# A change to a kernel

A Trainium2 kernel in raw Bass. Each change is traced through the code before it is run; then its result is given, and at the end why.

## The inputs

From the reference program:

~~~python
kernel_name = 'mk_gnn_preln_d2_gnn_r64_13ce04'
~~~

The reference program's inputs, by name, type and shape:

~~~text
x: float32 [50000, 256]
src: int32 [12500]
dst: int32 [12500]
edge_attr_64: float32 [12500, 64]
edge_weight: float32 [12500]
L0_gnn_weight: float32 [256, 256]
L1_gnn_Wq: float32 [256, 256]
L1_gnn_Wk: float32 [256, 256]
L1_gnn_Wv: float32 [256, 256]
L1_gnn_W1: float32 [64, 256]
L1_gnn_b1: float32 [256]
L1_gnn_W2: float32 [256, 8]
L1_gnn_b2: float32 [8]
L1_gnn_Wo: float32 [256, 256]
L1_gnn_bo: float32 [256]
~~~

## The kernel

This version passes the check below. Parts that the changes do not touch are left out, as marked.

~~~python
import concourse.bass as bass
import numpy as np
from concourse import mybir
from contextlib import ExitStack
N, E, D, H, FE = 50000, 12500, 256, 8, 64
HD = D // H
P = 128
J = 7
T = -(-E // P)
G = T // J
EP = T * P
GE = J * P
NC = D // P
GH = G * H
EPS = 1e-5
BIG = 1e30
PAD_DST = 65535
SKIP = 1000000.0
QUADS = [list(range(a, min(a + 4, T))) for a in range(0, T, 4)]
NQ = len(QUADS)
NP = T // 2
OCTS = [list(range(a, min(a + 8, T))) for a in range(0, T, 8)]
NO = len(OCTS)
XQ = 4
BR = 6
NB = 3
NROW = N // P
NU = NROW // BR
TAIL = N - NROW * P
def pairs_of(q):
    return [t // 2 for t in QUADS[q] if t % 2 == 0]
def pairs_to(q):
    return 0 if q < 0 else QUADS[q][-1] // 2 + 1
def tiles_to(q):
    return 0 if q < 0 else QUADS[q][-1] + 1
A_UNITS = (1, 0, 1, 0, 1)
B_UNITS = (("pool",), ("pool", "pool"), ("pool", "dve"), ("pool", "pool"))
def bulk_plan():
    plan = {}
    u = 0
    for q in range(NQ):
        for _ in range(A_UNITS[q % len(A_UNITS)]):
            plan.setdefault(("A", q), []).append((u, "dve"))
            u += 1
    for q in range(NQ):
        for e in B_UNITS[q % len(B_UNITS)]:
            if u < NU:
                plan.setdefault(("B", q), []).append((u, e))
                u += 1
    while u < NU:
        plan.setdefault(("S", 0), []).append((u, "pool"))
        u += 1
    return plan
V_BUBBLE = ((4, 1), (6, 1), (8,))
V_EXP = 8
V_SM = sum(sum(v) for v in V_BUBBLE)
PLAN = bulk_plan()
BY = {u: e for v in PLAN.values() for u, e in v}
NTH = {u: sum(1 for w in range(u) if BY[w] == BY[u]) for u in range(NU)}
def gnn_program(nc, x, dst, src, wgt, eattr, W, Wq, Wk, Wv, W1, b1, W2, b2, Wo, bo, out):
    f32 = mybir.dt.float32
    bf16 = mybir.dt.bfloat16
    i32 = mybir.dt.int32
    ALU = mybir.AluOpType
    ACT = mybir.ActivationFunctionType
    AX = mybir.AxisListType.X
    x1_d = nc.dram_tensor("x1_rows", (EP, D), f32, kind="Internal").ap()
    bias_d = nc.dram_tensor("bias_rows", (H, EP), f32, kind="Internal").ap()
    cont_d = nc.dram_tensor("cont", (EP + 1,), f32, kind="Internal").ap()
    ctx = ExitStack()
    with ctx:
        def sb(name, shape, dt=f32):
            return ctx.enter_context(nc.sbuf_tensor(name, shape, dt))
        def sem(name):
            return ctx.enter_context(nc.semaphore(name))
        def sems(name, n):
            return [sem(f"{name}_{i}") for i in range(n)]
        store = sb("store", [P, T * D])
        xr = sb("x_ring", [P, XQ * 4 * D])
        bulk = [sb(f"bulk{i}", [P, BR * D]) for i in range(NB)]
        tailb = sb("bulk_tail", [TAIL, D])
        Wsb, Wqsb, Wksb, Wvsb, Wosb = (sb(n, [P, NC, D]) for n in ("W_sb", "Wq_sb", "Wk_sb", "Wv_sb", "Wo_sb"))
        W1sb = sb("W1_sb", [P, D])
        W2sb = sb("W2_sb", [P, NC, 32])
        b1c = sb("b1_col", [P, NC])
        b2c = sb("b2_col", [P, 1])
        biasT = [sb(f"biasT{i}", [P, 2 * P]) for i in range(2)]
        bob = sb("bo_all", [P, D])
        bo3 = sb("bo_parts", [65, D], bf16)
        ones3 = sb("ones_parts", [65, P], bf16)
        ident = sb("ident", [P, P])
        identb = sb("ident_b", [T, T], bf16)
        contb = sb("cont_b", [T, P], bf16)
        endb = sb("end_b", [T, P], bf16)
        ones = sb("ones", [P, 1])
        iota1 = sb("iota1", [P, P])
        iotap = sb("iota_p", [P, 1])
        epsc = sb("eps", [P, 1])
        fcol = sb("first_col", [T, 1])
        key_step = sb("key_step", [T, P + 1])
        scol = sb("src_col", [P, T])
        wcol = sb("wgt_col", [P, T])
        sg_i = sb("src_gather", [P, T], i32)
        out_i = sb("out_scatter", [P, T], i32)
        slot_i = sb("slot_gather", [P, T], i32)
        patch_i = sb("patch_gather", [T, 1], i32)
        pm = sb("match", [P, T])
        taub = sb("tau", [P, T])
        skipc = sb("skip", [P, T])
        sc = sb("scores", [P, T, H])
        st6 = sb("st6", [P, 8, 6])
        mv = sb("mv", [P, 2, 8, 2])
        sd = sb("sd", [P, 2, 8])
        rs = sb("rs", [P, 2, 8])
        nm = sb("nm", [P, 2, 8])
        bo_r = sb("bo_rest", [P, D])
        bo_p = sb("bo_part", [P, D], bf16)
        flg = [sb(f"flags{i}", [P, 4 * P]) for i in range(2)]
        aT = [sb(f"aT{i}", [P, NC, 4 * P]) for i in range(2)]
        R = sb("stage", [P, 8960])
        col = sb("col", [GH, 4])
        carry = sb("carry", [GH, 2])
        hm = [R[:, i * D:(i + 1) * D] for i in range(8)]
# ... lines 124 to 142 left out
        S = [R[:, 3072 + i * 256:3328 + i * 256] for i in range(2)]
# ... lines 144 to 152 left out
        def slot(t):
            return store[:, t * D:(t + 1) * D]
        def region(p):
            return store[:, 2 * p * D:2 * (p + 1) * D]
        def hT(p):
            return region(p).rearrange("p (c e) -> p c e", c=NC)
        def xrow(t):
            a = (t // 4 % XQ) * 4 + t % 4
            return xr[:, a * D:(a + 1) * D]
        def xpair(p):
            a = (p // 2 % XQ) * 4 + p % 2 * 2
            return xr[:, a * D:(a + 2) * D]
        def xquad(q):
            a = q % XQ * 4
            return xr[:, a * D:(a + len(QUADS[q])) * D].rearrange("p (j d) -> p j d", d=D)
        def x1_rows(q):
            return x1_d.rearrange("(t p) d -> p t d", p=P)[:, QUADS[q][0]:QUADS[q][-1] + 1, :]
        bank = [ctx.enter_context(nc.psum_tensor(f"bank{i}", [P, 512], f32)) for i in range(8)]
        s_src, s_idx, s_w, s_wB, s_bo = (sem(n) for n in ("src_rows_in", "index_rows_in", "weights_in", "weights_late_in", "bo_in"))
# ... lines 172 to 177 left out
        st_x = sems("x1_stored", XQ)
        st_bias, s_bias = sems("bias_stored", 2), sem("bias_in")
        ef_in, sb_in = sems("ef_in", 2), sems("src_bcast_in", 2)
        var, sdr, rsr = sem("var_ready"), sem("sd_ready"), sem("rstd_ready")
        hr, hw, tA, fl, flc, sca, wA, x1r = (sem(n) for n in (
            "h_ready", "message_ready", "messages_in_psum", "flags_in_psum", "flags_ready", "scanned",
            "layer0_in_psum", "x1_ready"))
        abv, ky, km = sem("above_ready"), sem("keys_in_psum"), sem("keys_matched")
        eTp, eTs, hdp, hds, bps, bev = (sem(n) for n in (
            "eT_in_psum", "eT_ready", "hid_in_psum", "hid_ready", "bias_in_psum", "bias_ready"))
        s_slot, s_pt, s_pst = sem("slots_ready"), sem("patch_in"), sem("patch_stored")
        hs, hx, tS, cS, eP, sS, spP, cD, kP, qP, cQ, pr, rd = (sem(n) for n in (
            "hsrc_ready", "hdst_ready", "hsrcT_in_psum", "hsrcT_ready", "ends_in_psum", "spread_ready",
            "hdstT_in_psum", "hdstT_ready", "k_in_psum", "q_in_psum", "q_ready", "qk_ready", "score_ready"))
        s_flag, x_sb, x_ps, s_sm, pe_sm, act_sm, al_ps, s_al = (sem(n) for n in (
            "flags_loaded", "scores_ready", "scoresT_in_psum", "dve_softmax", "pe_softmax", "act_softmax",
            "pe_answer", "alpha_ready"))
        vP, vS, wv, tC, scc, fl2, flc2, wo, o4 = (sem(n) for n in (
            "v_in_psum", "v_ready", "weighted_v", "weighted_in_psum", "attn_scanned", "flags2_in_psum",
            "flags2_ready", "wo_in_psum", "out_rows_ready"))
        s_sc = sem("rows_scattered")
        bld, bst = sems("bulk_loaded", NB), sems("bulk_stored", NB)
        badd = {"pool": sem("bulk_added_pool"), "dve": sem("bulk_added_dve")}
        s_tail, s_tail2, s_tail3 = sem("tail_loaded"), sem("tail_added"), sem("tail_stored")
        def need(eng, s, value):
            if value > 0:
                eng.wait_ge(s, value)
        xb = x[0:NROW * P, :].rearrange("(p n) d -> p (n d)", p=P)
        ob = out[0:NROW * P, :].rearrange("(p n) d -> p (n d)", p=P)
        def load_unit(sp, u):
            if u < NU:
                need(sp, bst[u % NB], 16 * (u // NB))
                sp.dma_start(bulk[u % NB][:, :], xb[:, u * BR * D:(u + 1) * BR * D]).then_inc(bld[u % NB], 16)
        def store_unit(sp, u):
            sp.wait_ge(badd[BY[u]], NTH[u] + 1)
            sp.dma_start(ob[:, u * BR * D:(u + 1) * BR * D], bulk[u % NB][:, :]).then_inc(bst[u % NB], 16)
        def bulk_turns(sp, step):
            for u, _ in PLAN.get(step, []):
                load_unit(sp, u + NB - 1)
                store_unit(sp, u)
        def bulk_adds(eng, engine, name, step):
            for u, e in PLAN.get(step, []):
                if e == name:
                    eng.wait_ge(bld[u % NB], 16 * (u // NB + 1))
                    v = bulk[u % NB][:, :].rearrange("p (r d) -> p r d", d=D)
                    engine.tensor_tensor(v, v, bob[:, None, :].to_broadcast([P, BR, D]), ALU.add).then_inc(badd[name], 1)
        block = ctx.enter_context(nc.Block())
        @block.sync
        def _(sp):
            sp.dma_start(src_i, src.rearrange("(t p) -> t p", p=P)).then_inc(s_src, 16)
            sp.dma_start(dst_i, dst[0:EP].rearrange("(t p) -> t p", p=P)).then_inc(s_idx, 16)
            sp.dma_start(nxt_i, dst[1:EP + 1].rearrange("(t p) -> t p", p=P)).then_inc(s_idx, 16)
            sp.dma_start(w_r, wgt.rearrange("(t p) -> t p", p=P)).then_inc(s_idx, 16)
            sp.dma_start(W1sb[0:FE, :], W1).then_inc(s_w, 16)
            sp.dma_start(W1sb[FE:P, :], W1).then_inc(s_w, 16)
            sp.wait_ge(pdve, 1)
            sp.dma_start(W2sb[:, :, 0:H], W2.rearrange("(c p) n -> p c n", p=P)).then_inc(s_w, 16)
            sp.dma_start(b1c[:, :], b1.rearrange("(c p) -> p c", p=P), allow_slow_non_contiguous=True).then_inc(s_w, 16)
            for k in range(4):
                sp.dma_start(b2c[32 * k:32 * k + H, :], b2.rearrange("(n o) -> n o", o=1),
                             allow_slow_non_contiguous=True).then_inc(s_w, 16)
            sp.dma_start(Wsb[:, :, :], W.rearrange("(c p) n -> p c n", p=P)).then_inc(s_w, 16)
            sp.dma_start(bob[:, :], bo[None, :].to_broadcast([P, D])).then_inc(s_bo, 16)
            def load_ef(o):
                if o < NO:
                    n = len(OCTS[o])
                    need(sp, eTp, o - 1)
                    sp.dma_start(ef[o % 2][:, 0:n * FE].rearrange("p (j f) -> p j f", f=FE),
                                 eattr.rearrange("(t p) f -> p t f", p=P)[:, 8 * o:8 * o + n, :]).then_inc(ef_in[o % 2], 16)
            def load_src(q):
                if q < NQ:
                    n = len(QUADS[q]) * P
                    need(sp, abv, q - 1)
                    if q == 0:
                        sp.wait_ge(s_cols, 1)
                    sp.dma_start(sbc[q % 2][:, 0:n],
                                 src[4 * q * P:4 * q * P + n][None, :].to_broadcast([T, n])).then_inc(sb_in[q % 2], 16)
            load_ef(0)
            load_ef(1)
            for u in range(NB - 1):
                load_unit(sp, u)
            sp.wait_ge(s_rows, 1)
            sp.dma_start(cont_d[1:EP + 1].rearrange("(t p) -> t p", p=P), w_eq).then_inc(s_cont_d, 16)
            sp.dma_start(cont_d[0:1].rearrange("(a b) -> a b", a=1), w_zero).then_inc(s_cont_d, 16)
            sp.wait_ge(s_cont_d, 32)
            load_src(0)
            load_src(1)
            for m, sbuf in ((Wq, Wqsb), (Wk, Wksb), (Wv, Wvsb), (Wo, Wosb)):
                sp.dma_start(sbuf[:, :, :], m.rearrange("(c p) n -> p c n", p=P)).then_inc(s_wB, 16)
            def store_bias(o):
                n = len(OCTS[o]) // 4
                sp.wait_ge(bev, o + 1)
                for k in range(4):
                    r, half = k // 2, k % 2
                    rows = bias_d.rearrange("n (i r e) -> n r i e", r=2, e=P)[:, r, 4 * o + half * n:4 * o + half * n + max(n, 1), :]
                    if n or half == 0:
                        w = max(n, 1) * P
                        sp.dma_start(rows, biasT[o % 2][32 * k:32 * k + H, 0:w]
                                     .rearrange("n (i e) -> n i e", e=P)).then_inc(st_bias[o % 2], 16)
            def store_x1(q):
                sp.wait_ge(x1r, pairs_to(q))
                sp.dma_start(x1_rows(q), xquad(q)).then_inc(st_x[q % XQ], 16)
            for q in range(NQ + 1):
                if q < NQ:
                    load_src(q + 2)
                    if q % 2 == 0:
                        load_ef(q // 2 + 2)
                if q >= 1:
                    store_x1(q - 1)
                if q % 2 == 0 and q > 0:
                    store_bias(q // 2 - 1)
                bulk_turns(sp, ("A", q))
            def load_x1(q):
                if q < NQ:
                    need(sp, spP, pairs_to(q - XQ))
                    sp.dma_start(xquad(q), x1_rows(q)).then_inc(x1_in[q % 4], 16)
            store_bias(NO - 1)
            sp.wait_ge(s_pt, 16)
            sp.dma_start(x1_d.rearrange("(t p) d -> p t d", p=P)[P - 1:P, :, :].rearrange("o t d -> (o t) d"),
                         patch).then_inc(s_pst, 16)
            sp.wait_ge(s_pst, 16)
            for q in range(3):
                load_x1(q)
            for q in range(NQ):
                load_x1(q + 3)
                bulk_turns(sp, ("B", q))
                if q == 1:
                    sp.wait_ge(bps, NO)
                    sp.wait_ge(km, NP)
                    for k, flags in enumerate((f_cont, f_next)):
                        sp.dma_start(flags, cont_d[k:EP + k].rearrange("(g e) -> g e", g=G)[:, None, :]
                                     .to_broadcast([G, H, GE])).then_inc(s_flag, 16)
                    for i in range(2):
                        sp.wait_ge(st_bias[i], 16 * sum(4 if len(OCTS[o]) > 2 else 2 for o in range(i, NO, 2)))
                    sp.dma_start(bias_all, bias_d.rearrange("n (g e) -> g n e", g=G)).then_inc(s_bias, 16)
            bulk_turns(sp, ("S", 0))
            sp.dma_start(tailb[:, :], x[NROW * P:N, :]).then_inc(s_tail, 16)
            sp.wait_ge(s_tail2, 1)
            sp.dma_start(out[NROW * P:N, :], tailb[:, :]).then_inc(s_tail3, 16)
            sp.wait_ge(spP, NP)
            for q in range(NQ):
                if q == XQ - 1:
                    sp.wait_ge(s_al, 1)
                need(sp, o4, pairs_to(q - XQ))
                sp.dma_start(xquad(q), x1_rows(q)).then_inc(xc_in[q % 4], 16)
        @block.gpsimd
        def _(pool):
            nc.gpsimd.memset(ident[:, :], 0.0).then_inc(s_cst, 1)
            nc.gpsimd.memset(diff, 0.0).then_inc(s_cst, 1)
            nc.gpsimd.iota(iota_i, pattern=[[1, P]], base=1, channel_multiplier=0).then_inc(s_cst, 1)
            nc.gpsimd.iota(iotap_i, pattern=[[0, 1]], base=0, channel_multiplier=1).then_inc(s_cst, 1)
            pool.wait_ge(s_cst, 4)
            nc.gpsimd.affine_select(out=ident[:, :], in_=ident[:, :], compare_op=ALU.not_equal, fill=1.0, base=0,
                                    pattern=[[-1, P]], channel_multiplier=1).then_inc(s_cst2, 1)
            nc.gpsimd.affine_select(out=diff, in_=diff, compare_op=ALU.not_equal, fill=1.0, base=0,
                                    pattern=[[-1, T]], channel_multiplier=1).then_inc(s_cst2, 1)
            pool.wait_ge(s_cst2, 2)
            nc.gpsimd.affine_select(out=diff, in_=diff, compare_op=ALU.not_equal, fill=-1.0, base=1,
                                    pattern=[[-1, T]], channel_multiplier=1).then_inc(s_cst2, 1)
            def gather_src(q):
                if q < NQ:
                    need(pool, xs_in[q % 4], 64 * (q // 4))
                    for t in QUADS[q]:
                        pool.indirect_dma_start(slot(t), None, x, bass.IndirectOffsetOnAxis(
                            ap=sg_i[:, t:t + 1], axis=0)).then_inc(xs_in[q % 4], 16)
            def gather_dst(q):
                if q < NQ:
                    need(pool, st_x[q % XQ], 16 * (q // XQ))
                    for t in QUADS[q]:
                        pool.indirect_dma_start(xrow(t), None, x, bass.IndirectOffsetOnAxis(
                            ap=out_i[:, t:t + 1], axis=0), bounds_check=N - 1,
                            oob_is_err=False).then_inc(xd_in[q % 4], 16)
            def overlay(q):
                if q < NQ:
                    need(pool, ov_in[q % 4], 64 * (q // 4))
                    for t in QUADS[q]:
                        pool.indirect_dma_start(slot(t), None, x1_d, bass.IndirectOffsetOnAxis(
                            ap=slot_i[:, t:t + 1], axis=0), bounds_check=EP - 1,
                            oob_is_err=False).then_inc(ov_in[q % 4], 16)
            pool.wait_ge(s_sg, 1)
            gather_src(0)
            gather_src(1)
            pool.wait_ge(s_cols, 1)
            gather_dst(0)
            gather_src(2)
            gather_dst(1)
            pool.wait_ge(s_bo, 16)
            for q in range(NQ):
                gather_src(q + 3)
                gather_dst(q + 2)
            for i in range(XQ):
                pool.wait_ge(st_x[i], 16 * len(range(i, NQ, XQ)))
            pool.wait_ge(s_patch_i, 1)
            pool.indirect_dma_start(patch, None, x1_d, bass.IndirectOffsetOnAxis(
                ap=patch_i[:, 0:1], axis=0)).then_inc(s_pt, 16)
            pool.wait_ge(s_pst, 16)
            pool.wait_ge(s_slot, 1)
            overlay(0)
            overlay(1)
            overlay(2)
            for q in range(NQ):
                overlay(q + 3)
                bulk_adds(pool, nc.gpsimd, "pool", ("B", q))
            bulk_adds(pool, nc.gpsimd, "pool", ("S", 0))
            pool.wait_ge(s_tail, 16)
            nc.gpsimd.tensor_tensor(tailb[:, :], tailb[:, :], bob[0:TAIL, :], ALU.add).then_inc(s_tail2, 1)
            for i in range(NB):
                pool.wait_ge(bst[i], 16 * len(range(i, NU, NB)))
            pool.wait_ge(s_tail3, 16)
            for t in range(T):
                pool.wait_ge(o4, t // 2 + 1)
                pool.indirect_dma_start(out, bass.IndirectOffsetOnAxis(ap=out_i[:, t:t + 1], axis=0),
                                        slot(t), None, bounds_check=N - 1, oob_is_err=False).then_inc(s_sc, 16)
            pool.wait_ge(s_sc, 16 * T)
        @block.scalar
        def _(act):
            def sqrt(k, n):
                act.wait_ge(var, k + 1)
                nc.scalar.activation(sd[:, k % 2, 0:n], mv[:, k % 2, 0:n, 1], ACT.Sqrt, bias=epsc[:, :]).then_inc(sdr, 1)
            act.wait_ge(pdve, 1)
            nc.scalar.activation(sd[:, 1, 0:1], epsc[:, :], ACT.Sqrt)
            act.wait_ge(s_w, 144)
            act.wait_ge(s_cols, 1)
            def relu(q, j):
                t = QUADS[q][j]
                if j == 0:
                    act.wait_ge(rsr, q + 1)
                    need(act, tA, q - 1)
                nc.scalar.activation(hm[t % 8], slot(t), ACT.Relu, bias=nm[:, q % 2, j:j + 1],
                                     scale=rs[:, q % 2, j:j + 1]).then_inc(hr, 1)
            def weigh(q, j):
                t = QUADS[q][j]
                act.wait_ge(hr, t + 1)
                nc.scalar.activation(hm[t % 8], hm[t % 8], ACT.Copy, scale=wcol[:, t:t + 1]).then_inc(hw, 1)
            def flags(q, ready, done, free):
                n = len(QUADS[q]) * P
                act.wait_ge(ready, q + 1)
                need(act, free, q - 1)
                nc.scalar.copy(flg[q % 2][:, 0:n], bank[2][:, 0:n]).then_inc(done, 1)
            def messages(q):
                if q < NQ:
                    n = len(QUADS[q])
                    relu(q, 0)
                    for j in range(1, n):
                        relu(q, j)
                        weigh(q, j - 1)
                    weigh(q, n - 1)
            def mlp_in(o):
                n = len(OCTS[o]) // 2 * P
                act.wait_ge(eTp, o + 1)
                need(act, hdp, 4 * o)
                nc.scalar.copy(eT2[:, 0:n], bank[6][:, 0:n]).then_inc(eTs, 1)
            def mlp_hid(o, c):
                n = len(OCTS[o]) // 2 * P
                if c == 0:
                    need(act, bps, o)
                for r in range(2):
                    act.wait_ge(hdp, 4 * o + 2 * c + r + 1)
                    nc.scalar.activation(hid[:, c, r, 0:n], bank[6 + r][:, 0:n], ACT.Relu,
                                         bias=b1c[:, c:c + 1]).then_inc(hds, 1)
            def mlp_out(o):
                n = len(OCTS[o]) * P // 4
                act.wait_ge(bps, o + 1)
                need(act, st_bias[o % 2], 64 * (o // 2))
                nc.scalar.activation(biasT[o % 2][:, 0:n], bank[7][:, 0:n], ACT.Identity, bias=b2c[:, :]).then_inc(bev, 1)
            sqrt(0, len(QUADS[0]))
            messages(0)
            sqrt(1, len(QUADS[1]))
            for q in range(NQ):
                if q % 2 == 0:
                    mlp_in(q // 2)
                flags(q, fl, flc, sca)
                if q % 2 == 0 and q > 0:
                    mlp_out(q // 2 - 1)
                messages(q + 1)
                if q + 2 < NQ:
                    sqrt(q + 2, len(QUADS[q + 2]))
                mlp_hid(q // 2, q % 2)
                if q == NQ - 1 and q % 2 == 0:
                    mlp_hid(q // 2, 1)
            mlp_out(NO - 1)
            def relu_b(q, j):
                n = len(QUADS[q])
                if j == 0:
                    act.wait_ge(rsr, NQ + q + 1)
                k = (NQ + q) % 2
                t = QUADS[q][j % n]
                row, done = (slot(t), hs) if j < n else (xrow(t), hx)
                nc.scalar.activation(row, row, ACT.Relu, bias=nm[:, k, j:j + 1],
                                     scale=rs[:, k, j:j + 1]).then_inc(done, 1)
            act.wait_ge(bps, NO)
            act.wait_ge(sca, NQ)
            sqrt(NQ, 8)
            for j in range(8):
                relu_b(0, j)
            sqrt(NQ + 1, 8)
            def copy_hT(p):
                act.wait_ge(tS, p + 1)
                nc.scalar.copy(region(p), bank[p % 2][:, :]).then_inc(cS, 1)
            def copy_hd(p):
                act.wait_ge(spP, p + 1)
                need(act, qP, p - 1)
                nc.scalar.copy(hd[p % 2].rearrange("p c e -> p (c e)"), bank[2 + p % 2][:, :]).then_inc(cD, 1)
            def copy_q(p):
                act.wait_ge(qP, p + 1)
                need(act, pr, p - 1)
                nc.scalar.activation(qsb[p % 2], bank[5][:, :], ACT.Copy, scale=float(1.0 / np.sqrt(HD))).then_inc(cQ, 1)
            for q in range(NQ):
                rest = list(range(2 * len(QUADS[q + 1]))) if q + 1 < NQ else []
                half = len(rest) // 2
                for i, p in enumerate(pairs_of(q)):
                    copy_hT(p)
                    if p > 0:
                        copy_q(p - 1)
                    copy_hd(p)
                    for j in rest[i * half:(i + 1) * half]:
                        relu_b(q + 1, j)
                if q + 2 < NQ:
                    sqrt(NQ + q + 2, 2 * len(QUADS[q + 2]))
            copy_q(NP - 1)
            def copy_v(p):
                act.wait_ge(vP, p + 1)
                nc.scalar.copy(region(p), bank[6 + p % 2][:, :]).then_inc(vS, 1)
            for p in range(V_EXP):
                copy_v(p)
            act.wait_ge(act_sm, 1)
            nc.scalar.activation(ex, xs, ACT.Exp).then_inc(act_sm, 1)
            for p in range(V_EXP, V_SM):
                copy_v(p)
            for q in range(NQ):
                flags(q, fl2, flc2, scc)
                for p in range(V_SM + 2 * q, min(V_SM + 2 * q + 2, NP)):
                    copy_v(p)
        @block.vector
        def _(dve):
            marks = [0]
            def link(ins):
                marks[0] += 1
                ins.then_inc(s_sm, 1)
                dve.wait_ge(s_sm, marks[0])
            nc.vector.memset(ones[:, :], 1.0)
            nc.vector.memset(w_zero, 0.0)
            nc.vector.memset(skipc[:, :], SKIP)
            nc.vector.memset(W2sb[:, :, :], 0.0)
            nc.vector.memset(b2c[:, :], 0.0)
            nc.vector.memset(bo3[:, :], 0.0)
            nc.vector.memset(ones3[:, :], 1.0)
# ... lines 525 to 574 left out
            nc.vector.tensor_tensor(res[:, 0:T - 1], res[:, 0:T - 1], base[:, 0:T - 1], ALU.add).then_inc(s_colr, 1)
            def stats(k, rows, lo, last):
                for i, (s, v, r) in enumerate(rows):
                    dve.wait_ge(s, v)
                    ins = nc.vector.bn_stats(st6[:, lo + i, :], r)
                if last:
                    link(ins)
                    need(dve, rsr, k - 1)
                    for i in range(lo + len(rows)):
                        ins = nc.vector.bn_aggr(mv[:, k % 2, i, :], st6[:, i, :])
                    ins.then_inc(var, 1)
            def rstd(k, n):
                dve.wait_ge(sdr, k + 1)
                link(nc.vector.reciprocal(rs[:, k % 2, 0:n], sd[:, k % 2, 0:n]))
                nc.vector.scalar_tensor_tensor(nm[:, k % 2, 0:n], mv[:, k % 2, 0:n, 0], -1.0, rs[:, k % 2, 0:n],
                                               ALU.mult, ALU.mult).then_inc(rsr, 1)
            def landed(q):
                return 64 * (q // 4) + 16 * len(QUADS[q])
            def stats_a(q):
                stats(q, [(xs_in[q % 4], landed(q), slot(t)) for t in QUADS[q]], 0, True)
            def rstd_a(q):
                need(dve, hr, tiles_to(q - 2))
                rstd(q, len(QUADS[q]))
            def nodes_above(q):
                n = len(QUADS[q]) * P
                dve.wait_ge(sb_in[q % 2], 16 * (q // 2 + 1))
                need(dve, ky, pairs_to(q - 2))
                nc.vector.tensor_scalar(above[q % 2][:, 0:n], sbc[q % 2][:, 0:n], fcol[:, :], None,
                                        ALU.is_ge).then_inc(abv, 1)
            def scan_quad(q, in_ps, flags_in, free, done):
                n = len(QUADS[q]) * P
                dve.wait_ge(in_ps, q + 1)
                dve.wait_ge(flags_in, q + 1)
                need(dve, free, pairs_to(q - 2))
                need(dve, done, q)
                for c in range(NC):
                    first = 0.0 if q == 0 else aT[(q - 1) % 2][:, c, 4 * P - 1:4 * P]
                    ins = nc.vector.tensor_tensor_scan(aT[q % 2][:, c, 0:n], flg[q % 2][:, 0:n], bank[c][:, 0:n],
                                                       first, ALU.mult, ALU.add)
                ins.then_inc(done, 1)
            def add_x(p):
                q = p // 2
                dve.wait_ge(wA, p + 1)
                dve.wait_ge(xd_in[q % 4], landed(q))
                nc.vector.scalar_tensor_tensor(xpair(p), bank[3 + p % 2][:, :], 0.0, xpair(p),
                                               ALU.max, ALU.add).then_inc(x1r, 1)
            def match(p):
                dve.wait_ge(ky, p + 1)
                for j in range(2):
                    t = 2 * p + j
                    keys = bank[5][:, j * (P + 1):j * (P + 1) + P]
                    nc.vector.scalar_tensor_tensor(keys, keys, scol[:, t:t + 1], iota1[:, :], ALU.is_equal, ALU.mult,
                                                   accum_out=pm[:, t:t + 1])
                nc.vector.tensor_copy(taub[:, 2 * p:2 * p + 2], bank[5][:, 0:2 * (P + 1)]
                                      .rearrange("p (j k) -> p j k", k=P + 1)[:, :, P]).then_inc(km, 1)
# ... lines 630 to 638 left out
            for q in range(NQ):
                scan_quad(q, tA, flc, wA, sca)
                if q + 2 < NQ:
                    stats_a(q + 2)
                pair_x = pairs_of(q - 1) if q > 0 else []
                pair_m = pairs_of(q)
                for i in range(2):
# ... lines 646 to 666 left out
            nc.vector.tensor_copy(bo3[64:65, :], bo_r[64:65, :]).then_inc(s_bo3, 1)
            def stats_b(q, half):
                n = len(QUADS[q])
                rows = ([(ov_in[q % 4], landed(q), slot(t)) for t in QUADS[q]] if half == 0 else
                        [(x1_in[q % 4], 16 * (q // 4 + 1), xrow(t)) for t in QUADS[q]])
                stats(NQ + q, rows, half * n, half == 1)
            def rstd_b(q):
                if q < 2:
                    dve.wait_ge(hr, tiles_to(NQ + q - 2))
                else:
                    dve.wait_ge(hx, tiles_to(q - 2))
                rstd(NQ + q, 2 * len(QUADS[q]))
            def spread_matrix(p):
                if p < NP:
                    dve.wait_ge(eP, p + 1)
                    need(dve, spP, p - 1)
                    nc.vector.tensor_scalar(S[p % 2], bank[6][:, 0:2 * P], iotap[:, :], None,
                                            ALU.is_equal).then_inc(sS, 1)
            def multiply(p):
                if p >= 0:
                    dve.wait_ge(kP, p + 1)
                    dve.wait_ge(cQ, p + 1)
                    need(dve, rd, p - 1)
                    nc.vector.tensor_tensor(prod[p % 2], bank[4 + 3 * (p % 2)][:, :], qsb[p % 2], ALU.mult).then_inc(pr, 1)
            def reduce_heads(p):
                if p >= 0:
                    dve.wait_ge(pr, p + 1)
                    heads = prod[p % 2].rearrange("p (j n e) -> p j n e", j=2, e=HD)
                    g, j = 2 * p // J, 2 * p % J
                    if j < J - 1:
                        ins = nc.vector.tensor_reduce(sc4[:, j:j + 2, g, :], heads, AX, ALU.add)
                    else:
                        nc.vector.tensor_reduce(sc4[:, j, g, :], heads[:, 0, :, :], AX, ALU.add)
                        ins = nc.vector.tensor_reduce(sc4[:, 0, g + 1, :], heads[:, 1, :, :], AX, ALU.add)
                    ins.then_inc(rd, 1)
# ... lines 702 to 734 left out
            def both_scans(values, is_max):
                flags = (neg_cont, neg_next) if is_max else (f_cont, f_next)
                o0, o1, init = (ALU.add, ALU.max, -BIG) if is_max else (ALU.mult, ALU.add, 0.0)
                def scans(first_f, first_b):
                    nc.vector.tensor_tensor_scan(fwd, flags[0], values, first_f, o0, o1)
                    link(nc.vector.tensor_tensor_scan(bwd[:, ::-1], flags[1][:, ::-1], values[:, ::-1], first_b, o0, o1))
# ... lines 741 to 745 left out
                for i in range(4):
                    v = bank[2][0:1, i * GH:(i + 1) * GH].rearrange("o (g n) -> o n g", n=H)
                    v = v[:, :, ::-1] if i % 2 else v
                    ins = nc.vector.tensor_copy(lin_in[:, i, :].rearrange("o (n g) -> o n g", n=H), v)
                link(ins)
# ... lines 751 to 757 left out
                for i in range(2):
                    v = lin_carry[:, i, :].rearrange("o (g n) -> o n g", n=H)
                    v = v[:, :, ::-1] if i else v
                    ins = nc.vector.tensor_copy(v[:, :, 1:G], lin_out[:, i, :].rearrange("o (n g) -> o n g", n=H)[:, :, 0:G - 1])
                ins.then_inc(pe_sm, 1)
# ... lines 763 to 765 left out
            both_scans(xs, True)
            link(nc.vector.tensor_tensor(total, fwd, bwd, ALU.max))
            nc.vector.tensor_tensor(xs, xs, total, ALU.subtract).then_inc(act_sm, 1)
            dve.wait_ge(act_sm, 2)
# ... lines 770 to 779 left out
            def weigh(q):
                if q < NQ:
                    for p in pairs_of(q):
                        dve.wait_ge(vS, p + 1)
                        v = region(p).rearrange("p (m e) -> p m e", e=HD)
                        a = al[:, 2 * p:2 * p + 2, :].rearrange("p t n -> p (t n)")[:, :, None].to_broadcast([P, 2 * H, HD])
                        nc.vector.tensor_tensor(v, v, a, ALU.mult).then_inc(wv, 1)
            def add_x1(p):
                q = p // 2
                dve.wait_ge(wo, p + 1)
                dve.wait_ge(xc_in[q % 4], 16 * (q // 4 + 1))
                nc.vector.tensor_tensor(region(p), bank[3 + p % 2][:, :], xpair(p), ALU.add).then_inc(o4, 1)
            weigh(0)
            for q in range(NQ):
                scan_quad(q, tC, flc2, wo, scc)
                weigh(q + 1)
                for p in pairs_of(q - 1) if q > 0 else []:
                    add_x1(p)
            for p in pairs_of(NQ - 1):
                add_x1(p)
        @block.tensor
        def _(pe):
            def mm(o, lhsT, rhs, start=True, stop=True):
                return nc.tensor.matmul(o, lhsT, rhs, start=start, stop=stop)
            def transpose(o, i):
                n = i.shape[0]
                return nc.tensor.transpose(o, i, ident[0:n, 0:n])
            def spread_row(table, t, o):
                return mm(o, identb[:, t:t + 1].to_broadcast([T, P]), table[:, :])
            pe.wait_ge(s_cst2, 3)
            pe.wait_ge(s_srcf, 1)
            transpose(bank[4][:, 0:T], w_src).then_inc(s_tr, 1)
            pe.wait_ge(s_idx, 48)
            pe.wait_ge(s_rows, 1)
            transpose(bank[5][:, T:2 * T], w_r).then_inc(s_tr, 1)
            transpose(bank[5][:, 2 * T:3 * T], w_fin).then_inc(s_tr, 1)
            mm(bank[6][0:T, 0:P], diff, w_key).then_inc(s_tr, 1)
            mm(bank[6][0:T, P:P + 1], diff, w_eq[:, P - 1:P]).then_inc(s_tr, 1)
            mm(bank[7][0:1, 0:T], w_end[:, 0:1], ident[0:T, 0:T]).then_inc(s_run, 1)
            mm(bank[7][0:1, T:2 * T], w_eq[:, P - 1:P], ident[0:T, 0:T]).then_inc(s_run, 1)
            pe.wait_ge(s_colr, 1)
            mm(bank[3][0:T, 0:1], res_row, ones[0:1, 0:1]).then_inc(s_runT, 1)
            pe.wait_ge(s_cols, 1)
            pe.wait_ge(s_w, 144)
            pe.wait_ge(s_patch_i, 1)
            def flags(q, read_out, done):
                need(pe, read_out, q)
                for j, t in enumerate(QUADS[q]):
                    ins = spread_row(contb, t, bank[2][:, j * P:(j + 1) * P])
                ins.then_inc(done, 1)
            def flip(q, row, ready, per, scanned, done):
                need(pe, scanned, q)
                for j, t in enumerate(QUADS[q]):
                    pe.wait_ge(ready, t // per + 1)
                    for c in range(NC):
                        ins = transpose(bank[c][:, j * P:(j + 1) * P], row(t)[:, c * P:(c + 1) * P])
                ins.then_inc(done, 1)
            def layer0(p):
                q = p // 2
                pe.wait_ge(sca, q + 1)
                need(pe, x1r, p - 1)
                for j in range(2):
                    e = (p % 2 * 2 + j) * P
                    for c in range(NC):
                        ins = mm(bank[3 + p % 2][:, j * D:(j + 1) * D], aT[q % 2][:, c, e:e + P], Wsb[:, c, :],
                                 start=(c == 0), stop=(c == NC - 1))
                ins.then_inc(wA, 1)
            def keys(p):
                q = p // 2
                pe.wait_ge(abv, q + 1)
                need(pe, km, p)
                for j in range(2):
                    e = (p % 2 * 2 + j) * P
                    ins = mm(bank[5][:, j * (P + 1):(j + 1) * (P + 1)], above[q % 2][:, e:e + P], key_step[:, :])
                ins.then_inc(ky, 1)
            def mlp_flip(o):
                pe.wait_ge(ef_in[o % 2], 16 * (o // 2 + 1))
                need(pe, hds, 4 * o)
                for i in range(len(OCTS[o]) // 2):
                    ins = transpose(bank[6][:, i * P:(i + 1) * P], ef[o % 2][:, 2 * i * FE:2 * (i + 1) * FE])
                ins.then_inc(eTp, 1)
            def mlp_first(o, c):
                n = len(OCTS[o]) // 2 * P
                pe.wait_ge(eTs, o + 1)
                for r in range(2):
                    if c == 1:
                        pe.wait_ge(hds, 4 * o + r + 1)
                    elif r == 1:
                        need(pe, bev, o)
                    mm(bank[6 + r][:, 0:n], W1sb[r * FE:(r + 1) * FE, c * P:(c + 1) * P],
                       eT2[r * FE:(r + 1) * FE, 0:n]).then_inc(hdp, 1)
            def mlp_second(o):
                n = len(OCTS[o]) * P // 4
                pe.wait_ge(hds, 4 * o + 4)
                for c in range(NC):
                    for k in range(4):
                        r, half = k // 2, k % 2
                        ins = nc.tensor.matmul(bank[7][32 * k:32 * (k + 1), 0:n], W2sb[:, c, :],
                                               hid[:, c, r, half * n:(half + 1) * n], start=(c == 0), stop=(c == NC - 1))
                ins.then_inc(bps, 1)
            flags(0, flc, fl)
            for q in range(NQ):
                if q % 2 == 0:
                    mlp_flip(q // 2)
                flip(q, lambda t: hm[t % 8], hw, 1, sca, tA)
                if q + 1 < NQ:
                    flags(q + 1, flc, fl)
                pair_w = pairs_of(q - 1) if q > 0 else []
                pair_k = pairs_of(q)
                for i in range(2):
                    if i < len(pair_w):
                        layer0(pair_w[i])
                    if i < len(pair_k):
                        keys(pair_k[i])
                mlp_first(q // 2, q % 2)
                if q == NQ - 1 and q % 2 == 0:
                    mlp_first(q // 2, 1)
                if q % 2 == 1 or q == NQ - 1:
                    mlp_second(q // 2)
            for p in pairs_of(NQ - 1):
                layer0(p)
            def run_ends(p):
                if p < NP:
                    need(pe, sS, p)
                    for j in range(2):
                        ins = spread_row(endb, 2 * p + j, bank[6][:, j * P:(j + 1) * P])
                    ins.then_inc(eP, 1)
            def flip_src(p):
                pe.wait_ge(hs, 2 * p + 2)
                need(pe, cS, p - 1)
                for j in range(2):
                    for c in range(NC):
                        ins = transpose(bank[p % 2][:, c * 2 * P + j * P:c * 2 * P + (j + 1) * P],
                                        slot(2 * p + j)[:, c * P:(c + 1) * P])
                ins.then_inc(tS, 1)
            def spread_dst(p):
                pe.wait_ge(hx, 2 * p + 2)
                pe.wait_ge(sS, p + 1)
                need(pe, cD, p - 1)
                for j in range(2):
                    for c in range(NC):
                        ins = mm(bank[2 + p % 2][:, c * 2 * P + j * P:c * 2 * P + (j + 1) * P],
                                 xrow(2 * p + j)[:, c * P:(c + 1) * P], S[p % 2][:, j * P:(j + 1) * P])
                ins.then_inc(spP, 1)
            def project(o, lhs, w, done):
                for j in range(2):
                    for c in range(NC):
                        ins = mm(o[:, j * D:(j + 1) * D], lhs[:, c, j * P:(j + 1) * P], w[:, c, :],
                                 start=(c == 0), stop=(c == NC - 1))
                ins.then_inc(done, 1)
            def k_and_q(p):
                if p >= 0:
                    pe.wait_ge(cS, p + 1)
                    need(pe, pr, p - 1)
                    project(bank[4 + 3 * (p % 2)], hT(p), Wksb, kP)
                    pe.wait_ge(cD, p + 1)
                    need(pe, cQ, p)
                    project(bank[5], hd[p % 2], Wqsb, qP)
            pe.wait_ge(hds, 4 * NO)
            pe.wait_ge(flc, NQ)
            run_ends(0)
            pe.wait_ge(bev, NO)
            pe.wait_ge(km, NP)
            pe.wait_ge(x1r, NP)
            pe.wait_ge(s_wB, 64)
            for p in range(NP):
                run_ends(p + 1)
                flip_src(p)
                spread_dst(p)
                k_and_q(p - 1)
            k_and_q(NP - 1)
            def values(p):
                need(pe, vS, p - 1)
                project(bank[6 + p % 2], hT(p), Wvsb, vP)
            pe.wait_ge(rd, NP)
            pe.wait_ge(cS, NP)
            for j in range(J):
                ins = transpose(bank[j // 4][0:GH, (j % 4) * P:(j % 4 + 1) * P],
                                sc4[:, j, :, :].rearrange("p g n -> p (g n)"))
                if j in (3, J - 1):
                    ins.then_inc(x_ps, 1)
            pe.wait_ge(cD, NP)
# ... lines 962 to 982 left out
            def output(p):
                q = p // 2
                pe.wait_ge(scc, q + 1)
                need(pe, o4, p - 1)
                o = bank[3 + p % 2]
                for j in range(2):
                    e = (p % 2 * 2 + j) * P
                    for c in range(NC):
                        mm(o[:, j * D:(j + 1) * D], aT[q % 2][:, c, e:e + P], Wosb[:, c, :], start=(c == 0), stop=False)
                    ins = mm(o[:, j * D:(j + 1) * D], ones3[:, :], bo3[:, :], start=False)
                ins.then_inc(wo, 1)
            pe.wait_ge(s_bo3, 1)
            flags(0, flc2, fl2)
            for q in range(NQ):
                flip(q, slot, wv, 2, scc, tC)
                if q + 1 < NQ:
                    flags(q + 1, flc2, fl2)
                for p in pairs_of(q - 1) if q > 0 else []:
                    output(p)
                for p in range(V_SM + 2 * q, min(V_SM + 2 * q + 2, NP)):
# ... lines 1003 to 1005 left out
def kernel(**inputs):
# ... lines 1007 to 1026 left out
    args = [nc.dram_tensor(k, v.shape, _mybir.dt.from_np(v.dtype), kind="ExternalInput").ap() for k, v in arrays.items()]
    out = nc.dram_tensor("out_x", (N, D), _mybir.dt.float32, kind="ExternalOutput").ap()
    gnn_program(nc, *args, out)
    r = _run(nc, [arrays], core_ids=[0])
    return r.results[0]["out_x"]
~~~

## The check

Each version is built for the chip and then run in the instruction-level simulator with its race detector on. The run must end, and the outputs must be finite and agree with the reference within bounds. A version can fail by a data race, a semaphore race, a deadlock, NaN or inf, wrong values, a read of memory that it has not written, or a refusal by the build. The simulator fills memory that was never written with NaN and refuses most reads of bytes that still belong to an earlier tile. The race detector takes semaphore waits and drains, with what follows from them, as order. Queue order serves between TensorE's matmuls and transposes, except in the row-tile case below; on another engine it does not order a compute instruction's write after an earlier compute instruction's read, whatever the distance. It also counts as data races, when nothing orders them, two engines on one PSUM bank and 32-partition quadrant, reads included; two matmuls from different row tiles of one tiling mode into one bank and quadrant; and two Pool instructions in which different Q7 cores both read or both write the same 16 partitions, the cores being counted from each operand's start partition. A wait on an engine's compute instruction covers its earlier compute instructions. Most reads of SBUF or PSUM bytes last written under another tensor's name are refused, padding included.

## Change 1, to the kernel above

~~~diff
--- before.py
+++ after.py
@@ -35,6 +35,10 @@
     return 0 if q < 0 else QUADS[q][-1] + 1
 A_UNITS = (1, 0, 1, 0, 1)
 B_UNITS = (("pool",), ("pool", "pool"), ("pool", "dve"), ("pool", "pool"))
+def halves(o):
+    return [(r, i) for r in range(2) for i in range(2 if len(OCTS[o]) > 2 else 1)]
+def half_width(o):
+    return max(len(OCTS[o]) // 4, 1) * P
 def bulk_plan():
     plan = {}
     u = 0
@@ -265,15 +269,13 @@
             for m, sbuf in ((Wq, Wqsb), (Wk, Wksb), (Wv, Wvsb), (Wo, Wosb)):
                 sp.dma_start(sbuf[:, :, :], m.rearrange("(c p) n -> p c n", p=P)).then_inc(s_wB, 16)
             def store_bias(o):
-                n = len(OCTS[o]) // 4
+                n = half_width(o) // P
                 sp.wait_ge(bev, o + 1)
-                for k in range(4):
-                    r, half = k // 2, k % 2
-                    rows = bias_d.rearrange("n (i r e) -> n r i e", r=2, e=P)[:, r, 4 * o + half * n:4 * o + half * n + max(n, 1), :]
-                    if n or half == 0:
-                        w = max(n, 1) * P
-                        sp.dma_start(rows, biasT[o % 2][32 * k:32 * k + H, 0:w]
-                                     .rearrange("n (i e) -> n i e", e=P)).then_inc(st_bias[o % 2], 16)
+                for r, half in halves(o):
+                    k = 2 * r + half
+                    rows = bias_d.rearrange("n (i r e) -> n r i e", r=2, e=P)[:, r, 4 * o + half * n:4 * o + (half + 1) * n, :]
+                    sp.dma_start(rows, biasT[o % 2][32 * k:32 * k + H, 0:n * P]
+                                 .rearrange("n (i e) -> n i e", e=P)).then_inc(st_bias[o % 2], 16)
             def store_x1(q):
                 sp.wait_ge(x1r, pairs_to(q))
                 sp.dma_start(x1_rows(q), xquad(q)).then_inc(st_x[q % XQ], 16)
@@ -436,7 +438,7 @@
                     nc.scalar.activation(hid[:, c, r, 0:n], bank[6 + r][:, 0:n], ACT.Relu,
                                          bias=b1c[:, c:c + 1]).then_inc(hds, 1)
             def mlp_out(o):
-                n = len(OCTS[o]) * P // 4
+                n = half_width(o)
                 act.wait_ge(bps, o + 1)
                 need(act, st_bias[o % 2], 64 * (o // 2))
                 nc.scalar.activation(biasT[o % 2][:, 0:n], bank[7][:, 0:n], ACT.Identity, bias=b2c[:, :]).then_inc(bev, 1)
@@ -869,11 +871,11 @@
                     mm(bank[6 + r][:, 0:n], W1sb[r * FE:(r + 1) * FE, c * P:(c + 1) * P],
                        eT2[r * FE:(r + 1) * FE, 0:n]).then_inc(hdp, 1)
             def mlp_second(o):
-                n = len(OCTS[o]) * P // 4
+                n = half_width(o)
                 pe.wait_ge(hds, 4 * o + 4)
                 for c in range(NC):
-                    for k in range(4):
-                        r, half = k // 2, k % 2
+                    for r, half in halves(o):
+                        k = 2 * r + half
                         ins = nc.tensor.matmul(bank[7][32 * k:32 * (k + 1), 0:n], W2sb[:, c, :],
                                                hid[:, c, r, half * n:(half + 1) * n], start=(c == 0), stop=(c == NC - 1))
                 ins.then_inc(bps, 1)
~~~

### Trace

1. The diff, in order.
 - New module functions `halves(o)`, a list of (r, i), and `half_width(o)`, a column count.
 - `store_bias`: bounds come from `half_width(o) // P` and the loop from `halves(o)`. It touches `biasT`, `bias_d`, `st_bias` and the wait on `bev`.
 - `mlp_out`: the ScalarE copy of `bank[7]` into `biasT` takes its width from `half_width(o)`.
 - `mlp_second`: matmul width and loop. It touches `bank[7]`, `W2sb`, `hid` and `bps`.

2. Sizes. E = 12500 gives T = 98, NP = 49, NQ = 25 (the last quad is tiles 96, 97) and NO = 13 (octs 0..11 have 8 tiles, oct 12 has 2). For o in 0..11, `halves` is (0,0),(0,1),(1,0),(1,1) and `half_width` is 2*128 = 256. For o = 12, `halves` is (0,0),(1,0) and `half_width` is max(0,1)*128 = 128. Both functions read only `OCTS` and `P`, module names set above them. No printed local rebinds `halves` or `half_width`.

3. `store_bias` at o = 0: n = 2, k = 0,1,2,3. The DRAM slice is `4*o + half*n : 4*o + (half+1)*n`, giving 0:2 and 2:4. The old bound was half*2 + 2, the same. Source partitions are 32k..32k+7 and columns 0:256. At o = 6 the slices are 24:26 and 26:28, also as before. Four DMAs add 64 to `st_bias[0]`.

4. `store_bias` at o = 12: n = 1, so slice 48:49 for r = 0 from partitions 0:8, and for r = 1 from partitions 64:72, columns 0:128. The i dimension is 12544/256 = 49, so 48 is the last index and in bounds. The old code with n = 0 issued the same two DMAs of 128 columns. Do the semaphore totals still meet the later waits? The sync wait is `16 * sum(4 if len(OCTS[o]) > 2 else 2 ...)`: for i = 0, six full octs and the short one give 16*26 = 416, and the code issues 6*4 + 2 = 26 DMAs. For i = 1 it is six full octs, 384. Both totals are reached and neither is exceeded.

5. `mlp_second` at o = 0 and at o = 6: n = 256, k runs 0..3 in the old order, and `hid[:, c, r, half*256:(half+1)*256]` reads columns up to 512, the width `mlp_hid` writes (8//2*128 = 512). Nothing differs for full octs.

6. `mlp_second` at o = 12. The old width was 64, and k = 1 and 3 put edges 64:128 on other partitions, which `store_bias` did not send. The stored columns 64:128 of k = 0, 2 were left in `biasT[0]` from oct 10. The new width is 128 and covers all edges of tiles 96 (r = 0) and 97 (r = 1) in k = 0 and k = 2. Does `hid` hold 128 fresh columns? `mlp_hid` has n = 2//2*128 = 128, and at q = 24 it runs c = 0, then c = 1 through `if q == NQ - 1 and q % 2 == 0`. PE waits for `hds` at 4*12+4 = 52, the count after these four. So the operand is complete, and the stored bias now matches the edge that each column names.

7. Legality. The output is 32 partitions starting at 0 or 64 of `bank[7]`, 128 fp32 columns inside one 2 KiB bank. The stationary operand is `W2sb[:, c, :]`, 128 x 32. For c = 0 `start` is set, for c = 1 it is not. As the Trainium skill's page on PSUM states, a first matmul clears the written bits over the bank in the quadrants it writes. So k = 0 clears quadrant 0 and k = 2 clears quadrant 2, and neither disturbs the other's open group. The order c0k0, c0k2, c1k0, c1k2 adds correctly.

8. `mlp_out(12)` reads `bank[7][:, 0:128]` on all 128 partitions, yet quadrants 1 and 3 are no longer written by `mlp_second(12)`. Are those bytes unwritten, foreign or racing? `mlp_first(12, 1)` with r = 1 runs `mm(bank[6 + r][:, 0:n], ...)`, n = 128, with all 128 output partitions, under the same tensor name. Quadrants 1 and 3 therefore hold finite pre-ReLU hidden values. That matmul precedes `mlp_second(12)` on PE, and `act.wait_ge(bps, 13)` covers both. The results land in `biasT[0]` rows 32:64 and 96:128. The DMAs take rows 0:8 and 64:72 only, so these values reach no consumer. `b2c` was memset over all rows before the b2 DMAs, hence the bias operand is written too.

9. Bank conflict between row tiles. `mlp_first` takes `W1sb` rows 0:64 into bank 6 and 64:128 into bank 7, then `mlp_second` uses full-height operands into bank 7. PE waits on `hds` 52 between them, which ScalarE raises only after reading the `hdp` result. The first-layer write is therefore complete, and ScalarE's own reads of bank 7 have also ended. Removing k = 1, 3 removes writes, not waits.

10. The `bps` increment. `ins` is now the c = 1, k = 2 matmul, the last in program order. TensorE matmuls complete in program order, per the skill's TensorE page, and a wait on it covers the earlier ones. `bps` still rises by one per oct to 13, as the waits for `NO` need.

11. `biasT[0]` at o = 12: the write now covers columns 64:128, which oct 10's DMAs read. `need(act, st_bias[0], 64 * 6)` is 384, the full count of octs 0,2,..,10, so all those DMAs have finished. Afterwards the sync engine's `bev` wait at 13 orders both DMAs behind the activation. Reuse of bank 7 by `k_and_q` sits behind `pe.wait_ge(bev, NO)`.

12. Input padding in `kernel` is left out. The tail of tile 97 (edges 12500 on) was already transposed and passed through the hidden layers, so no new input bytes are read there. Only its bias columns change, from stale ones to computed ones.

13. Weighing. Full octs are unchanged, and the short oct gains a bias for every edge with matching semaphore totals. The riskiest new access is ScalarE's read of quadrants 1 and 3 of bank 7 at o = 12. It is closed by the full-height write of `mlp_first(12, 1)` and `act.wait_ge(bps, o + 1)`. The forecast is that the version passes, with last-oct values closer to the intended formula.

Verdict before the run: it passes the check (chance of passing: 96 in 100).

### Result

The version passed the check. It also gave the right result on a Trainium2 chip.

## Why change 1 passed

A near version failed with a data race:

~~~text
RaceCondition: Single-core race (core 0)
READ(biasT0) without proper synchronization with prior op WRITE(biasT0) which is Activation instruction #39, but this READ is only synchronized with Activation instructions through #38. The current op is SDMA packets on HWDGE queue of SP (qSPDynamicHW) engines 0,1,2,3,4,5,6,7 (#35 on engine 0).
Prior Instruction I-2149 : ACT Activation wait:S[bias_in_psum]>=1 out=[dt.float32@biasT0_set:[[256, 128], [1, 256]]] in=[dt.float32@bank7_set:[[512, 128], [1, 256]], dt.float32@b2_col_set:[[1, 128], [1, 1]], 1, 0] func=ActivationFunctionType.Identity  update:S[bias_ready]++1
[cut]
~~~

From that version to this one:

~~~diff
--- before.py
+++ after.py
@@ -271,4 +271,5 @@
             def store_bias(o):
                 n = half_width(o) // P
+                sp.wait_ge(bev, o + 1)
                 for r, half in halves(o):
                     k = 2 * r + half
~~~

The edit rewrites `store_bias`, whose DMAs run on the sync queue and read `biasT[o % 2]`, a buffer that ScalarE writes in `mlp_out`. That handoff is the easiest place to break. `sp.wait_ge(bev, o + 1)` stands before the loop over `halves(o)`, and the activation ends with `.then_inc(bev, 1)`, so oct o's DMAs issue only after its bias is written.

The near version differs by that line alone. Its message names the pair: a READ of `biasT0` by SP DMA packets against Activation I-2149, which waits `bias_in_psum` >= 1 and updates `bias_ready`, hence oct 0. The read was ordered only through Activation #38, not #39. The preceding `store_x1` waits on `x1r`, which is DVE's; it likely supplies the order through #38, but cannot cover this activation.

The deciding rule comes from the message and the code: a DMA read must be ordered, by semaphore waits or drains and what follows from them, after the compute write that fills its source; here the wait on `bev`, which that write increments, does it.

In the short oct, both loops use the same `halves(12)`. Its two DMAs read 128 columns, all written by `mlp_out`, and `st_bias[0]` still totals 416. The unused quadrants of `bank[7]` hold `mlp_first`'s output, so `mlp_out` reads written bytes.

The trace in hindsight. The forecast was right. Step 11 names the deciding order, `bev` before the DMAs, though worked only for oct 12; step 1 lists the wait, and the near run fails at oct 0. Steps 4 and 8 close the other real risks: 26 DMAs give 416 and six full odd octs give 384, and quadrants 1 and 3 of bank 7 are written by `mlp_first(12, 1)`. The result settles the doubt over that bank 7 read and the row-tile doubt of step 9. Step 12 touches left-out lines of `kernel` but rests on nothing unseen.

To carry over. When a loop that issues DMAs out of a double buffer is rewritten, check that the wait on the producer's completion semaphore still stands before the first DMA for every trip, and that DMA counts per buffer still match later waits.
